# A change to a kernel

A Trainium2 kernel in raw Bass. Each change is traced through the code before it is run; then its result is given, and at the end why.

## The inputs

From the reference program:

~~~python
kernel_name = 'mk_prb_d1_jaxref_r8_002e7b'
_drawn_inputs = setup_inputs
def setup_inputs(seed: int=0):
    np.random.seed(seed)
    _w = jnp.asarray
    def _L0_attn_setup():
        import jax, jax.numpy as jnp
        import numpy as np
        D_MODEL = 512
        N_Q = 32
        N_KV = 8
        HD = 128
        SLIDE = 64
        def _gqa_swa_attention(q, k, v, slide):
            B, Hq, N, D = q.shape
            Hkv = k.shape[1]
            G = Hq // Hkv
            qg = q.reshape(B, Hkv, G, N, D)
            scale = 1.0 / jnp.sqrt(jnp.asarray(D, q.dtype))
            s = jnp.einsum('bhgnd,bhmd->bhgnm', qg, k) * scale
            i = jnp.arange(N)[:, None]
            j = jnp.arange(N)[None, :]
            mask = j <= i
            if slide > 0:
                mask = mask & (i - j < slide)
            s = jnp.where(mask[None, None, None], s, jnp.asarray(-jnp.inf, s.dtype))
            p = jax.nn.softmax(s, axis=-1)
            o = jnp.einsum('bhgnm,bhmd->bhgnd', p, v)
            return o.reshape(B, Hq, N, D)
        key = jax.random.key(seed)
        ks = jax.random.split(key, 5)
        std = 0.01
        x = jax.random.normal(ks[0], (2, 256, D_MODEL), dtype=jnp.float32)
        wq = jax.random.normal(ks[1], (N_Q * HD, D_MODEL), dtype=jnp.float32) * std
        wk = jax.random.normal(ks[2], (N_KV * HD, D_MODEL), dtype=jnp.float32) * std
        wv = jax.random.normal(ks[3], (N_KV * HD, D_MODEL), dtype=jnp.float32) * std
        wo = jax.random.normal(ks[4], (D_MODEL, N_Q * HD), dtype=jnp.float32) * std
        return {'x': x, 'wq': wq, 'wk': wk, 'wv': wv, 'wo': wo}
    _L0_attn_in = _L0_attn_setup()
    def _L0_ffn_setup():
        import jax, jax.numpy as jnp
        import numpy as np
        TOP_K = 2
        key = jax.random.key(seed)
        k0, k1, k2 = jax.random.split(key, 3)
        B, S, D, H, E = (4, 256, 512, 512, 8)
        sc = 1.0 / np.sqrt(D).astype(np.float32)
        x = jax.random.normal(k0, (B, S, D), dtype=jnp.float32)
        W_gate = jax.random.normal(k1, (D, E), dtype=jnp.float32) * sc
        b_gate = jnp.zeros((E,), dtype=jnp.float32)
        W_e = jax.random.normal(k2, (E, D, H), dtype=jnp.float32) * sc
        b_e = jnp.zeros((E, H), dtype=jnp.float32)
        return {'x': x, 'W_gate': W_gate, 'b_gate': b_gate, 'W_e': W_e, 'b_e': b_e}
    _L0_ffn_in = _L0_ffn_setup()
    _d = {'L0_attn_x': _L0_attn_in['x'], 'L0_attn_wq': _L0_attn_in['wq'], 'L0_attn_wk': _L0_attn_in['wk'], 'L0_attn_wv': _L0_attn_in['wv'], 'L0_attn_wo': _L0_attn_in['wo'], 'L0_ffn_W_gate': _L0_ffn_in['W_gate'], 'L0_ffn_b_gate': _L0_ffn_in['b_gate'], 'L0_ffn_W_e': _L0_ffn_in['W_e'], 'L0_ffn_b_e': _L0_ffn_in['b_e']}
    _x0 = _d['L0_attn_x']
    _d['L0_attn_x'] = jax.random.normal(jax.random.fold_in(jax.random.key(seed), 1), (2, 512, 512), dtype=_x0.dtype)
    del _x0
    return _d
def setup_inputs(seed=0):
    import zlib
    import numpy as np
    out = dict(_drawn_inputs(seed))
    spreads = {'L0_ffn_b_gate': (0.0, 0.1), 'L0_ffn_b_e': (0.0, 0.1)}
    factors = {'L0_attn_wq': 8.0, 'L0_attn_wk': 8.0, 'L0_attn_wv': 3.003, 'L0_attn_wo': 2.969}
    for name, (base, spread) in spreads.items():
        noise = np.random.default_rng([zlib.crc32(name.encode()), seed]).standard_normal(out[name].shape)
        drawn = base * np.exp(spread * noise) if base else spread * noise
        out[name] = jnp.asarray(drawn.astype(out[name].dtype))
    for name, factor in factors.items():
        out[name] = (out[name] * factor).astype(out[name].dtype)
    return out
~~~

## The kernel

This version passes the check below. Parts that the changes do not touch are left out, as marked.

~~~python
import concourse.bass as bass
from concourse import mybir
from contextlib import ExitStack
P = 128
NB, NTOK, DM = 2, 512, 512
ROWS = NB * NTOK
T = ROWS // P
TB = NTOK // P
KC = DM // P
HD = 128
HG = 4
G = 8
E = 8
W = 64
NJ = NTOK // W
KCOLS = W + NTOK
MT = 24
MP = MT // G
NEG = -3.0e38
EPS = 1e-5
ITEM = [("k", 0), ("v", 0), ("q", 0), ("t", 0), ("q", 1), ("t", 1), ("q", 2), ("q", 3)]
NI = len(ITEM)
# ... lines 23 to 31 left out
SLOT = {"e0a": 0, "e0b": 1, "o0": 2, "o1": 3, "e1a": 0, "e1b": 1, "kv": 2, "q0": 3, "q1": 0, "e2a": 1, "e2b": 2}
FIRST = ["kv", "q0", "q1"]
# ... lines 34 to 37 left out
def split_count(g, name, last=False):
    return NF + g * NC + chunks_of(last).index(name) + 1
def arrived(g, name, last=False):
    slot = SLOT[name]
    ahead = sum(SLOT[c] == slot for c in FIRST)
    a_pass = sum(SLOT[c] == slot for c in CHUNKS)
    order = chunks_of(last)
    return 16 * ahead + g * (16 * a_pass) + 16 * sum(SLOT[c] == slot for c in order[:order.index(name) + 1])
def build(nc, x, wq, wkv, wo, wg, bg, we, be, out):
    fp32, f32r, bf16 = mybir.dt.float32, mybir.dt.float32r, mybir.dt.bfloat16
    u32, i32 = mybir.dt.uint32, mybir.dt.int32
    ALU = mybir.AluOpType
    ACT = mybir.ActivationFunctionType
    AX = mybir.AxisListType
# ... lines 52 to 58 stand in the diff
        def sb(name, shape, dt=fp32):
            return ctx.enter_context(nc.sbuf_tensor(name, shape, dt))
        def pair(name, shape):
            return sb(name + "_hi", shape, f32r), sb(name + "_lo", shape, f32r)
        def sem(name):
            return ctx.enter_context(nc.semaphore(name))
# ... lines 65 to 69 left out
        stage = sb("stage", [P, 4, 1024])
# ... lines 71 to 74 left out
        ring = sb("ring", [P, 4, DM])
        pr = ring[:, 0:2, :].rearrange("p b (c n) -> p b c n", c=4)
        xg = ring[:, 2:4, :]
        pT = pair("pT", [P, 2, HG, W])
        oT = pair("oT", [P, HG, P])
        xgT = pair("xgT", [P, KC, P])
        acc = sb("acc", [P, T, DM])
        y = sb("y", [P, DM])
        be_b = sb("be_b", [P, DM])
        ident = sb("ident", [P, P])
# ... lines 85 to 89 left out
        stats = be_b[:, 192:240].rearrange("p (t n) -> p t n", n=6)
        mv = sb("mv", [P, T, 2])
        ve, sd, rs, tmp = (sb(n, [P, T]) for n in ("ve", "sd", "rs", "tmp"))
# ... lines 93 to 99 left out
        iota_t = sb("iota_t", [P, MT])
        steps = sb("steps", [P, 8])
        before = be_b[:, 256:320].rearrange("p (e f) -> p e f", f=E)
        lg = be_b[:, 0:64].rearrange("p (t e) -> p t e", e=E)
        top = be_b[:, 64:128].rearrange("p (t n) -> p t n", n=8)
        topi = be_b[:, 128:192].bitcast(u32).rearrange("p (t n) -> p t n", n=8)
        topf = sb("topf", [P, T, 2])
# ... lines 107 to 119 stand in the diff
        cmp_n = scratch[:, 384:448].rearrange("p (e j) -> p e j", j=8)
# ... lines 121 to 126 stand in the diff
            return ctx.enter_context(nc.psum_tensor(name, [P, 512], fp32))
        p_item = [bank("p_item0"), bank("p_item1")]
        p_s = [bank("p_s0"), bank("p_s1")]
        p_pt, p_o, p_out, p_y = bank("p_pt"), bank("p_o"), bank("p_out"), bank("p_y")
        p_ln = [p_pt, p_o]
        x_in = [sem(f"x_in{i}") for i in range(T)]
        small_in = sem("small_in")
        w_in = [sem(f"w_in{i}") for i in range(4)]
        w_hi, w_split = sem("w_hi"), sem("w_split")
        be_in = sem("be_in")
        consts, wg_done, pool_chain, dve_chain = sem("consts"), sem("wg_done"), sem("pool_chain"), sem("dve_chain")
        cleared = sem("cleared")
        ln_var, ln_sd, ln_xn = sem("ln_var"), sem("ln_sd"), sem("ln_xn")
        ln_t, ln_hi, ln_lo = sem("ln_t"), sem("ln_hi"), sem("ln_lo")
        xn_kept = [sem(f"xn_kept{i}") for i in range(4)]
# ... lines 142 to 148 stand in the diff
        pt_mm, pt_hi, pt_lo = sem("pt_mm"), sem("pt_hi"), sem("pt_lo")
        o_mm, o_hi, o_lo = sem("o_mm"), sem("o_hi"), sem("o_lo")
        out_mm, out_acc = sem("out_mm"), sem("out_acc")
        idx_done = sem("idx_done")
        xg_in = [sem("xg_in0"), sem("xg_in1")]
        x_mm, x_hi, x_lo = sem("x_mm"), sem("x_hi"), sem("x_lo")
        y_mm, y_bias, y_relu = sem("y_mm"), sem("y_bias"), sem("y_relu")
        y_added = sem("y_added")
        summed, stored = sem("summed"), sem("stored")
        def F(a):
            return a.bitcast(fp32)
        def nth(g, half, i):
            return g * (2 * NI) + half * NI + i
        def items_in(step, last):
            return ([(1, i) for i in ITEMS_1.get(step, [])]
                    + [(2, i) for i in ITEMS_0.get(step, []) if not last])
        def unit(g, u):
            return FREE + g * T + u
        def tile(g, c):
            return FREE + g * MP + c
# ... lines 169 to 192 stand in the diff
                    s = SLOT[name]
                    prev = [c for c in order[:n] if SLOT[c] == s]
                    sp.wait_ge(w_split, split_count(g, prev[-1], last) if prev else NF + g * NC)
                    if name[0] == "e":
                        c, half = int(name[1]), "ab".index(name[2])
# ... lines 198 to 200 left out
                        sp.dma_start(stage[:, s, :], src).then_inc(w_in[s], 16)
                        if half == 1:
                            sp.wait_ge(y_bias, tile(g, c))
                            sp.dma_start(be_b[:, :], be[bass.ds(e, 1), :].rearrange("o n -> (o n)").partition_broadcast(P)
                                         ).then_inc(be_in, 16)
                    else:
                        sp.dma_start(stage[:, s, :], att[name](g + 1 if name in FIRST else g)).then_inc(w_in[s], 16)
# ... lines 208 to 217 left out
            sp.wait_ge(stored, 16 * T)
        @block.gpsimd
        def _(pool):
            pool.sem_inc(idx_done, FREE)
            chain = [0]
            def link(ins):
                chain[0] += 1
                ins.then_inc(pool_chain, 1)
                pool.wait_ge(pool_chain, chain[0])
            def select(a, op, fill, base, pattern, mult):
                link(nc.gpsimd.affine_select(out=a, in_=a, compare_op=op, fill=fill, base=base,
                                             pattern=pattern, channel_multiplier=mult))
            def iota(a, pattern, base, mult):
                nc.gpsimd.iota(a, pattern=pattern, base=base, channel_multiplier=mult,
                               allow_small_or_imprecise_dtypes=True)
# ... lines 233 to 239 stand in the diff
            nc.gpsimd.memset(F(xgT[0])[:, :, :], 0.0).then_inc(cleared, 1)
            pool.wait_ge(cleared, 1)
            pool.wait_ge(small_in, 32)
            link(nc.gpsimd.tensor_copy(xgT[0][:, :, 0:E], wg_f[:, :, :]))
            nc.gpsimd.tensor_tensor(xgT[0][:, :, E:2 * E], wg_f[:, :, :], F(xgT[0])[:, :, 0:E],
                                    ALU.subtract).then_inc(wg_done, 1)
            for b in range(NB):
                nc.gpsimd.memset(F(kT[0])[:, b, 0:W], 0.0)
                nc.gpsimd.memset(F(kT[1])[:, b, 0:W], 0.0)
            nc.gpsimd.memset(vT[:, 0:W], 0.0)
# ... lines 250 to 256 stand in the diff
            link(nc.gpsimd.memset(before[:, :, :], 1.0))
            select(before[:, :, :], ALU.is_gt, 0.0, 0, [[1, E], [-1, E]], 0)
            nc.gpsimd.tensor_tensor(carry[:, 0:1], iota_e[:, 0:1], iota_e[:, 0:1], ALU.add).then_inc(consts, 1)
            carried = [0]
# ... lines 261 to 266 left out
            def lo(name, count):
                pool.wait_ge(w_hi, count)
                hi_ap, lo_ap = halves[name]
                nc.gpsimd.tensor_tensor(lo_ap, stage[:, SLOT[name], :], F(hi_ap), ALU.subtract).then_inc(w_split, 1)
            def held():
                carried[0] = carried[0] % (3 * MP) + 1
# ... lines 273 to 297 stand in the diff
            def gather(g, c):
                pool.wait_ge(y_added, 16 * (NZ - MP + 1) + g * (16 * MP) + 16 * c)
                pool.wait_ge(x_mm, tile(g, 0) if c < 2 else tile(g, 1))
                held()
                nc.gpsimd.tensor_copy(idx[c][:, :], slot_token[:, bass.ds(g * MP + c, 1)]).then_inc(idx_done, 1)
# ... lines 303 to 307 left out
            def add(g, c):
                pool.wait_ge(y_relu, tile(g, c) + 1)
                pool.wait_ge(y_added, 16 * NZ + g * (16 * MP) + 16 * c)
# ... lines 311 to 333 left out
        def _(act):
# ... lines 335 to 342 left out
            def hi(name, count):
                act.wait_ge(w_in[SLOT[name]], count)
                nc.scalar.copy(hi_of[name], stage[:, SLOT[name], :]).then_inc(w_hi, 1)
            def item(g, half, i):
                kind, n = ITEM[i]
                if kind == "v":
                    return
                b = half % 2
                act.wait_ge(item_mm, nth(g, half, i) + 1)
                src = p_item[i % 2]
                if kind == "k":
                    nc.scalar.copy(kT[0][:, b, W:KCOLS], src[:, :]).then_inc(item_hi, 1)
                elif kind == "q":
                    nc.scalar.copy(qT[0][:, b, :, n, :],
                                   src[:, :].rearrange("p (j q) -> p j q", j=NJ)).then_inc(item_hi, 1)
# ... lines 358 to 384 stand in the diff
                        for c in range(4):
                            e = nc.scalar.activation(pr[:, s % 2, c, :], p_s[s % 2][:, c * P:(c + 1) * P], ACT.Exp,
                                                     bias=nmax[:, s % 2, c:c + 1], scale=1.0,
                                                     accum_out=rsum[:, s % 2, c:c + 1])
                        e.then_inc(p_exp, 1)
# ... lines 390 to 405 stand in the diff
                        act.wait_ge(y_added, 16 * NZ + g * (16 * MP) + 16 * c)
                        nc.scalar.activation(y[:, :], p_y[:, :], ACT.Relu, scale=0.5).then_inc(y_relu, 1)
                    if 1 <= s <= T:
                        act.wait_ge(o_mm, unit(g, s))
                        nc.scalar.copy(oT[0][:, :, :].rearrange("p h (j q) -> p j h q", j=2),
                                       p_o[:, :].rearrange("p (j h q) -> p j h q", j=2, h=HG)).then_inc(o_hi, 1)
                    if s in (2, 4):
                        act.wait_ge(y_mm, tile(g, s // 2))
# ... lines 414 to 423 left out
        def _(dve):
            for signal in (s_read, s_max, p_inv, p_norm, pt_lo, o_lo, out_acc, x_lo, y_bias):
                dve.sem_inc(signal, FREE)
            chain = [0]
            def link(ins):
                chain[0] += 1
                ins.then_inc(dve_chain, 1)
                dve.wait_ge(dve_chain, chain[0])
            def item(g, half, i):
                kind, n = ITEM[i]
                b = half % 2
                src = p_item[i % 2]
                if kind == "v":
                    dve.wait_ge(item_mm, nth(g, half, i) + 1)
                    nc.vector.tensor_copy(vT[:, W:KCOLS], src[:, :]).then_inc(item_out, 1)
                    return
                dve.wait_ge(item_hi, g * (2 * NH) + half * NH + HI_COUNT[i])
                if kind == "k":
                    nc.vector.tensor_tensor(kT[1][:, b, W:KCOLS], src[:, :], F(kT[0])[:, b, W:KCOLS],
                                            ALU.subtract).then_inc(item_out, 1)
                elif kind == "q":
                    nc.vector.tensor_tensor(qT[1][:, b, :, n, :], src[:, :].rearrange("p (j q) -> p j q", j=NJ),
                                            F(qT[0])[:, b, :, n, :], ALU.subtract).then_inc(item_out, 1)
                else:
# ... lines 448 to 495 stand in the diff
                dve.wait_ge(xn_kept[s], 16 * (T // 4))
            dve.wait_ge(ln_t, T)
            n_tk = 2 * T
            def over(a, n, m):
                return a.unsqueeze(2).to_broadcast([P, n, m])
            def row(a, n, m):
                return a.unsqueeze(1).to_broadcast([P, n, m])
            link(nc.vector.tensor_tensor(is_top, row(iota_e[:, :], n_tk, E),
                                         over(topf[:, :, :].rearrange("p t k -> p (t k)"), n_tk, E), ALU.is_equal))
# ... lines 505 to 534 stand in the diff
                        dve.wait_ge(s_mm, unit(g, s + 1))
                        for jj in range(2):
                            kind = 0 if s % TB == 0 and jj == 0 else 1
                            half = p_s[s % 2][:, jj * 256:jj * 256 + 256].rearrange("p (c n) -> p c n", c=2)
                            ins = nc.vector.scalar_tensor_tensor(
                                half, half, SCALE, mask[:, kind:kind + 1, :].to_broadcast([P, 2, P]),
                                ALU.mult, ALU.add)
                        ins.then_inc(s_read, 1)
# ... lines 543 to 548 stand in the diff
                    if s < T:
                        dve.wait_ge(p_exp, unit(g, s + 1))
                        nc.vector.reciprocal(rinv[:, :], rsum[:, s % 2, :]).then_inc(p_inv, 1)
                        dve.wait_ge(p_inv, unit(g, s + 1))
                        nc.vector.tensor_tensor(pr[:, s % 2, :, :], pr[:, s % 2, :, :], over(rinv[:, :], 4, P),
                                                ALU.mult).then_inc(p_norm, 1)
                    for half, i in mine[1:]:
                        item(g, half, i)
                    if s in X_STEP:
                        dve.wait_ge(x_hi, tile(g, X_STEP[s]) + 1)
                        nc.vector.tensor_tensor(xgT[1][:, :, :].rearrange("p k c -> p (k c)"), p_y[:, :],
                                                F(xgT[0])[:, :, :].rearrange("p k c -> p (k c)"),
                                                ALU.subtract).then_inc(x_lo, 1)
                    if s in Y_STEP:
                        c = Y_STEP[s]
# ... lines 564 to 574 stand in the diff
                        nc.vector.tensor_tensor(acc[:, u, :], p_out[:, :], acc[:, u, :], ALU.add).then_inc(out_acc, 1)
                    if 1 <= s <= T:
                        dve.wait_ge(o_hi, unit(g, s))
                        nc.vector.tensor_tensor(oT[1][:, :, :].rearrange("p h (j q) -> p j h q", j=2),
                                                p_o[:, :].rearrange("p (j h q) -> p j h q", j=2, h=HG),
                                                F(oT[0])[:, :, :].rearrange("p h (j q) -> p j h q", j=2),
                                                ALU.subtract).then_inc(o_lo, 1)
# ... lines 582 to 584 left out
            for t in range(T):
                dve.wait_ge(x_in[t], 32)
                dve.wait_ge(out_acc, unit(G - 1, t + 1))
                nc.vector.tensor_tensor(acc[:, t, :], acc[:, t, :], y_in[:, t, :], ALU.add).then_inc(summed, 1)
        @block.tensor
        def _(pe):
            for signal in (s_mm, pt_mm, o_mm, out_mm, x_mm, y_mm):
                pe.sem_inc(signal, FREE)
            def product(out_ap, terms):
                n = 0
                for (ah, al), (bh, bl) in terms:
                    for a, b in ((ah, bh), (ah, bl), (al, bh)):
                        n += 1
                        ins = nc.tensor.matmul(out_ap, a, b, start=(n == 1), stop=(n == 3 * len(terms)))
# ... lines 599 to 602 left out
            def item(g, half, i, last=False):
                kind, n = ITEM[i]
                b = half % 2
                dst = p_item[i % 2]
                if i == 0 and half != 1:
                    pe.wait_ge(w_split, 1 if half == 0 else split_count(g, "kv"))
                if i == 2 and half != 1:
                    pe.wait_ge(w_split, NF if half == 0 else split_count(g, "q1"))
                if half != 0 or i >= 2:
                    pe.wait_ge(item_out, nth(g, half, i - 1))
                if kind == "t":
                    for c in range(4):
                        j = n * 4 + c
                        ins = nc.tensor.transpose(dst[:, c * P:(c + 1) * P], vT[:, j * W:j * W + P], ident[:, :])
                else:
                    w, m = {"k": (w_kv, 0), "v": (w_kv, 1), "q": (w_q, n)}[kind]
# ... lines 619 to 626 stand in the diff
                for k in range(KC):
# ... lines 628 to 649 stand in the diff
                nc.tensor.matmul(p_out[:, (t + 1) * E:T * E], ones[:, :],
                                 member[:, t:t + 1, :].to_broadcast([P, n, E]), start=(t == 0), stop=False,
                                 skip_group_check=True)
            nc.tensor.matmul(p_out[:, 0:T * E], below[:, :], member[:, :, :].rearrange("p t e -> p (t e)"),
                             start=False, stop=True, skip_group_check=True)
            for t in range(T):
# ... lines 656 to 663 stand in the diff
                        b, t = divmod(s, TB)
                        pe.wait_ge(item_out, nth(g, 1 + b, 0))
                        pe.wait_ge(p_exp, unit(g, max(s - 1, 0)))
                        if s == 0:
                            pe.wait_ge(consts, 1)
                        for c in range(4):
                            j, hp = 2 * t + c // 2, c % 2
                            ins = product(p_s[s % 2][:, c * P:(c + 1) * P],
# ... lines 672 to 677 stand in the diff
                        c = X_STEP[s]
                        buf = XG_BUF[c]
                        per = XG_BUF.count(buf)
                        pe.wait_ge(xg_in[buf], g * (16 * per) + 16 * (XG_BUF[:c].count(buf) + 1))
                        pe.wait_ge(y_relu, tile(g, c))
                        for k in range(KC):
                            ins = nc.tensor.transpose(p_y[:, k * P:(k + 1) * P], xg[:, buf, k * P:(k + 1) * P],
                                                      ident[:, :])
                        ins.then_inc(x_mm, 1)
                    if s in Y_STEP:
                        c = Y_STEP[s]
# ... lines 689 to 701 stand in the diff
                            pe.wait_ge(w_split, split_count(g, "o1", last))
                        pe.wait_ge(o_lo, unit(g, u + 1))
                        pe.wait_ge(out_acc, unit(g, u))
                        product(p_out[:, :], [(cut(oT, A, h, A), cut(w_o, A, h, A)) for h in range(HG)]
                                ).then_inc(out_mm, 1)
                    if 1 <= s <= T:
                        u = s - 1
                        b, t = divmod(u, TB)
                        pe.wait_ge(pt_lo, unit(g, u + 1))
                        pe.wait_ge(o_lo, unit(g, u))
                        for jj in range(2):
                            ins = product(p_o[:, jj * 256:(jj + 1) * 256],
                                          [(cut(v, A, b * NJ + 2 * t + jj, A), cut(pT, A, jj, A, A))])
                        ins.then_inc(o_mm, 1)
# ... lines 716 to 745 left out
~~~

## The check

Each version is built for the chip and then run in the instruction-level simulator with its race detector on. The run must end, and the outputs must be finite and agree with the reference within bounds. A version can fail by a data race, a semaphore race, a deadlock, NaN or inf, wrong values, a read of memory that it has not written, or a refusal by the build. The simulator fills memory that was never written with NaN and refuses most reads of bytes that still belong to an earlier tile. The race detector takes semaphore waits and drains, with what follows from them, as order. Queue order serves between TensorE's matmuls and transposes, except in the row-tile case below; on another engine it does not order a compute instruction's write after an earlier compute instruction's read, whatever the distance. It also counts as data races, when nothing orders them, two engines on one PSUM bank and 32-partition quadrant, reads included; two matmuls from different row tiles of one tiling mode into one bank and quadrant; and two Pool instructions in which different Q7 cores both read or both write the same 16 partitions, the cores being counted from each operand's start partition. A wait on an engine's compute instruction covers its earlier compute instructions. Most reads of SBUF or PSUM bytes last written under another tensor's name are refused, padding included.

## Change 1, to the kernel above

~~~diff
--- before.py
+++ after.py
@@ -52,7 +52,6 @@
     SCALE = float(HD) ** -0.5
     xn_rows = nc.dram_tensor("xn_rows", (ROWS + P, DM), fp32, kind="Internal").ap()
     y_rows = nc.dram_tensor("y_rows", (ROWS + P, DM), fp32, kind="Internal").ap()
-    table = nc.dram_tensor("slot_tokens", (P * MT, 1), i32, kind="Internal").ap()
     NZ = 3
     ctx = ExitStack()
     with ctx:
@@ -107,13 +106,14 @@
         tiles_e, tile0, tile1 = (sb(n, [P, E]) for n in ("tiles_e", "tile0", "tile1"))
         expert_f = sb("expert_f", [P, MT])
         expert = sb("expert", [P, MT], i32)
-        rank, rtile, rfull, rpos = (sb(n, [P, 2 * T]) for n in ("rank", "rtile", "rfull", "rpos"))
-        slot = sb("slot", [P, 2 * T], u32)
-        token = sb("token", [P, T], i32)
-        no_token = sb("no_token", [P, MT], i32)
+        rank, rtile, rfull, pos, in_tile, off = (sb(n, [P, 2 * T]) for n in
+                                                 ("rank", "rtile", "rfull", "pos", "in_tile", "off"))
+        base_t = sb("base_t", [P, 2 * T])
+        lane = sb("lane", [P, 1])
+        lane_rows = sb("lane_rows", [P, 1])
         slot_token = sb("slot_token", [P, MT], u32)
         idx = [sb(f"idx{c}", [P, 1], u32) for c in range(MP)]
-        scratch = ring[:, 0:2, :].rearrange("p b n -> p (b n)")
+        scratch = ring[:, :, :].rearrange("p b n -> p (b n)")
         is_top = scratch[:, 0:128].rearrange("p (a e) -> p a e", e=E)
         prod = scratch[:, 128:256].rearrange("p (a e) -> p a e", e=E)
         cmp_q = scratch[:, 256:368].rearrange("p (a j) -> p a j", j=7)
@@ -121,6 +121,10 @@
         prod_e = scratch[:, 448:512].rearrange("p (e f) -> p e f", f=E)
         cmp_t = scratch[:, 512:704].rearrange("p (i e) -> p i e", e=E)
         prod2 = scratch[:, 704:832].rearrange("p (a e) -> p a e", e=E)
+        is_tile = scratch[:, 1024:1408].rearrange("p (a i) -> p a i", i=MT)
+        row_parts = scratch[:, 1408:1792].bitcast(bf16).rearrange("p (a h i) -> p a h i", h=2, i=MT)
+        iota_p = be_b[:, 352:480]
+        is_lane = stage[:, 1, :].bitcast(bf16).rearrange("p (a n) -> p a n", n=P)
         lgT = stage[:, 1, :]
         y_in = stage[:, :, :].rearrange("p s (t n) -> p (s t) n", n=DM)
         def bank(name):
@@ -142,7 +146,7 @@
         pad_kept = sem("pad_kept")
         lgT_mm, lgT_out, lg_mm, lg_read = sem("lgT_mm"), sem("lgT_out"), sem("lg_mm"), sem("lg_read")
         member_done, rank_mm, routed = sem("member_done"), sem("rank_mm"), sem("routed")
-        table_clear, table_done, table_in = sem("table_clear"), sem("table_done"), sem("table_in")
+        lanes_done, table_mm, table_done = sem("lanes_done"), sem("table_mm"), sem("table_done")
         item_mm, item_hi, item_out = sem("item_mm"), sem("item_hi"), sem("item_out")
         s_mm, s_read, s_max = sem("s_mm"), sem("s_read"), sem("s_max")
         p_exp, p_inv, p_norm = sem("p_exp"), sem("p_inv"), sem("p_norm")
@@ -169,24 +173,23 @@
         block = ctx.enter_context(nc.Block())
         @block.sync
         def _(sp):
+            att = {"kv": lambda g: wkv[g, :, :], "q0": lambda g: wq[g, :, 0:1024], "q1": lambda g: wq[g, :, 1024:2048],
+                   "o0": lambda g: wo[g, :, 0:1024], "o1": lambda g: wo[g, :, 1024:2048]}
             for t in range(T):
                 sp.dma_start(acc[:, t, :], x[t * P:(t + 1) * P, :]).then_inc(x_in[t], 16)
+                if t == TB - 1:
+                    sp.dma_start(stage[:, SLOT["kv"], :], att["kv"](0)).then_inc(w_in[SLOT["kv"]], 16)
             sp.dma_start(wg_f[:, :, :], wg.rearrange("(k p) e -> p k e", p=P)).then_inc(small_in, 16)
             sp.dma_start(bg_b[:, :], bg.partition_broadcast(P)).then_inc(small_in, 16)
-            att = {"kv": lambda g: wkv[g, :, :], "q0": lambda g: wq[g, :, 0:1024], "q1": lambda g: wq[g, :, 1024:2048],
-                   "o0": lambda g: wo[g, :, 0:1024], "o1": lambda g: wo[g, :, 1024:2048]}
-            for c in FIRST:
+            for c in FIRST[1:]:
                 sp.dma_start(stage[:, SLOT[c], :], att[c](0)).then_inc(w_in[SLOT[c]], 16)
             sp.wait_ge(cleared, 1)
             sp.dma_start(xn_rows[ROWS:ROWS + P, :], y[:, :]).then_inc(pad_kept, 16)
-            sp.dma_start(table.rearrange("(p i) o -> p (i o)", p=P), no_token[:, :]).then_inc(table_clear, 16)
             for t in range(T):
                 sp.wait_ge(ln_xn, t + 1)
                 sp.dma_start(xn_rows[t * P:(t + 1) * P, :], ring[:, t % 4, :]).then_inc(xn_kept[t % 4], 16)
-            sp.wait_ge(table_done, 16 * 2 * T)
-            sp.dma_start(slot_token[:, :], table.rearrange("(p i) o -> p (i o)", p=P).bitcast(u32)).then_inc(table_in, 16)
-            sp.wait_ge(lg_read, 1)
             sp.wait_ge(routed, 1)
+            sp.wait_ge(table_mm, 1)
             def a_pass(g, last):
                 order = chunks_of(last)
                 for n, name in enumerate(order):
@@ -233,7 +236,10 @@
             link(nc.gpsimd.memset(ident[:, :], 0.0))
             select(ident[:, :], ALU.not_equal, 1.0, 0, [[-1, P]], 1)
             nc.gpsimd.memset(y[:, :], 0.0)
-            iota(no_token[:, :], [[0, MT]], ROWS, 1)
+            iota(lane[:, :], [[0, 1]], 0, 1)
+            iota(lane_rows[:, :], [[0, 1]], ROWS, 1)
+            iota(base_t[:, :], [[P, T], [0, 2]], -ROWS, 0)
+            iota(iota_p, [[1, P]], 0, 0)
             link(nc.gpsimd.memset(fold[:, :], 0.0))
             select(fold[:, :], ALU.not_equal, 1.0, 0, [[-1, E]], 1)
             select(fold[:, :], ALU.not_equal, 1.0, -E, [[-1, E]], 1)
@@ -250,7 +256,6 @@
             iota(iota_e[:, :], [[1, E]], 0, 0)
             iota(iota_t[:, :], [[1, MT]], 0, 0)
             iota(steps[:, :], [[P, 8]], 0, 0)
-            iota(token[:, :], [[P, T]], 0, 1)
             link(nc.gpsimd.memset(ones[:, :], 1.0))
             link(nc.gpsimd.memset(below[:, :], 1.0))
             select(below[:, :], ALU.is_gt, 0.0, 0, [[1, P]], -1)
@@ -273,25 +278,19 @@
                 n = carried[0]
                 nc.gpsimd.tensor_tensor(carry[:, n:n + 1], iota_e[:, 0:1], iota_e[:, 0:1], ALU.add)
             lo("kv", 1)
-            lo("q0", 2)
             link(nc.gpsimd.memset(mask[:, :, :], 0.0))
             for half in range(2):
                 m = mask[half * W:(half + 1) * W, :, :]
                 select(m, ALU.is_gt, NEG, 0, [[0, 2], [1, P]], -1)
                 select(m, ALU.is_ge, NEG, W, [[0, 2], [-1, P]], 1)
             link(nc.gpsimd.memset(mask[:, 0, 0:W], NEG))
+            lo("q0", 2)
             lo("q1", 3)
             y_parts = y_rows.rearrange("(z n p) d -> z p n d", z=NZ, p=P)
             for z in range(NZ):
                 nc.gpsimd.dma_start(y_parts[z, :, :, :], y[:, :].unsqueeze(1).to_broadcast([P, (ROWS + P) // P // NZ, DM])
                                     ).then_inc(y_added, 16)
-            pool.wait_ge(table_clear, 16)
-            pool.wait_ge(routed, 1)
-            for t in range(T):
-                for k in range(2):
-                    nc.gpsimd.indirect_dma_start(table, bass.IndirectOffsetOnAxis(ap=slot[:, 2 * t + k:2 * t + k + 1], axis=0),
-                                                 token[:, t:t + 1], None).then_inc(table_done, 16)
-            pool.wait_ge(table_in, 16)
+            pool.wait_ge(table_done, 1)
             pool.wait_ge(pad_kept, 16)
             for s in range(4):
                 pool.wait_ge(xn_kept[s], 16 * (T // 4))
@@ -358,27 +357,36 @@
                 else:
                     nc.scalar.copy(v[0][:, b * NJ + 4 * n:b * NJ + 4 * n + 4, :],
                                    src[:, :].rearrange("p (j d) -> p j d", j=4)).then_inc(item_hi, 1)
-            act.wait_ge(ln_var, 1)
-            nc.scalar.activation(sd[:, :], ve[:, :], ACT.Sqrt).then_inc(ln_sd, 1)
-            hi("kv", 16)
-            for t in range(T):
+            def root(half):
+                act.wait_ge(ln_var, half + 1)
+                at = slice(half * TB, (half + 1) * TB)
+                nc.scalar.activation(sd[:, at], ve[:, at], ACT.Sqrt).then_inc(ln_sd, 1)
+            def x_hi_half(t):
                 act.wait_ge(ln_t, t + 1)
                 nc.scalar.copy(xT[0][:, :, t * P:(t + 1) * P],
                                p_ln[t % 2][:, :].rearrange("p (k c) -> p k c", k=KC)).then_inc(ln_hi, 1)
-                if t == 1:
-                    hi("q0", 16)
-                if t == 3:
-                    hi("q1", 16)
+            root(0)
+            hi("kv", 16)
+            for t in range(TB):
+                x_hi_half(t)
+            hi("q0", 16)
+            hi("q1", 16)
+            root(1)
+            item(0, 0, 0)
+            for t in range(TB, T):
+                x_hi_half(t)
+            item(0, 0, 2)
             for h in range(2):
                 act.wait_ge(lgT_mm, h + 1)
                 nc.scalar.copy(lgT[:, h * 512:(h + 1) * 512], p_s[h][:, :]).then_inc(lgT_out, 1)
-            for i in range(NI):
+            for i in range(3, NI):
                 item(0, 0, i)
             def a_pass(g, last):
-                act.wait_ge(y_mm, tile(g, 0))
-                for name in ("e0a", "e0b"):
-                    hi(name, arrived(g, name, last))
                 for s in range(STEPS):
+                    if 1 <= s <= T:
+                        act.wait_ge(pt_mm, unit(g, s))
+                        nc.scalar.copy(pT[0][:, :, :, :].rearrange("p j h q -> p (j h q)"),
+                                       p_pt[:, :]).then_inc(pt_hi, 1)
                     if s < T:
                         act.wait_ge(s_max, unit(g, s + 1))
                         act.wait_ge(pt_mm, unit(g, max(s - 1, 0)))
@@ -390,16 +398,15 @@
                     for half, i in items_in(s, last):
                         item(g, half, i)
                     if s == 0:
+                        act.wait_ge(y_mm, tile(g, 0))
+                        for name in ("e0a", "e0b"):
+                            hi(name, arrived(g, name, last))
                         act.wait_ge(out_mm, unit(g, 0))
                         for name in ("o0", "o1"):
                             hi(name, arrived(g, name, last))
                     if s in X_STEP:
                         act.wait_ge(x_mm, tile(g, X_STEP[s]) + 1)
                         nc.scalar.copy(xgT[0][:, :, :].rearrange("p k c -> p (k c)"), p_y[:, :]).then_inc(x_hi, 1)
-                    if 1 <= s <= T:
-                        act.wait_ge(pt_mm, unit(g, s))
-                        nc.scalar.copy(pT[0][:, :, :, :].rearrange("p j h q -> p (j h q)"),
-                                       p_pt[:, :]).then_inc(pt_hi, 1)
                     if s in Y_STEP:
                         c = Y_STEP[s]
                         act.wait_ge(y_bias, tile(g, c) + 1)
@@ -448,48 +455,63 @@
                     at = slice(b * NJ + 4 * n, b * NJ + 4 * n + 4)
                     nc.vector.tensor_tensor(v[1][:, at, :], src[:, :].rearrange("p (j d) -> p j d", j=4),
                                             F(v[0])[:, at, :], ALU.subtract).then_inc(item_out, 1)
-            for t in range(T):
-                dve.wait_ge(x_in[t], 16)
-                nc.vector.bn_stats(stats[:, t, :], acc[:, t, :]).then_inc(dve_chain, 1)
-                chain[0] += 1
-            dve.wait_ge(dve_chain, chain[0])
-            for t in range(T):
-                last_ins = nc.vector.bn_aggr(mv[:, t, :], stats[:, t, :])
-            link(last_ins)
-            nc.vector.tensor_scalar(ve[:, :], mv[:, :, 1], EPS, None, ALU.add).then_inc(ln_var, 1)
-            dve.wait_ge(ln_sd, 1)
-            link(nc.vector.reciprocal(rs[:, :], sd[:, :]))
-            link(nc.vector.tensor_tensor(tmp[:, :], rs[:, :], rs[:, :], ALU.mult))
-            link(nc.vector.tensor_tensor(tmp[:, :], tmp[:, :], ve[:, :], ALU.mult))
-            link(nc.vector.tensor_scalar(tmp[:, :], tmp[:, :], -0.5, 1.5, ALU.mult, ALU.add))
-            link(nc.vector.tensor_tensor(rs[:, :], rs[:, :], tmp[:, :], ALU.mult))
+            def statistics(half):
+                at = slice(half * TB, (half + 1) * TB)
+                for t in range(half * TB, (half + 1) * TB):
+                    dve.wait_ge(x_in[t], 16)
+                    nc.vector.bn_stats(stats[:, t, :], acc[:, t, :]).then_inc(dve_chain, 1)
+                    chain[0] += 1
+                dve.wait_ge(dve_chain, chain[0])
+                for t in range(half * TB, (half + 1) * TB):
+                    ins = nc.vector.bn_aggr(mv[:, t, :], stats[:, t, :])
+                link(ins)
+                nc.vector.tensor_scalar(ve[:, at], mv[:, at, 1], EPS, None, ALU.add).then_inc(ln_var, 1)
+                dve.wait_ge(ln_var, half + 1)
+                dve.wait_ge(ln_sd, half + 1)
+                link(nc.vector.reciprocal(rs[:, at], sd[:, at]))
+                link(nc.vector.tensor_tensor(tmp[:, at], rs[:, at], rs[:, at], ALU.mult))
+                link(nc.vector.tensor_tensor(tmp[:, at], tmp[:, at], ve[:, at], ALU.mult))
+                link(nc.vector.tensor_scalar(tmp[:, at], tmp[:, at], -0.5, 1.5, ALU.mult, ALU.add))
+                link(nc.vector.tensor_tensor(rs[:, at], rs[:, at], tmp[:, at], ALU.mult))
+            def xn(t):
+                if t >= 4:
+                    dve.wait_ge(ln_t, t - 3)
+                    dve.wait_ge(xn_kept[t % 4], 16)
+                nc.vector.tensor_scalar(ring[:, t % 4, :], acc[:, t, :], mv[:, t, 0:1], rs[:, t:t + 1],
+                                        ALU.subtract, ALU.mult).then_inc(ln_xn, 1)
             def xlo(t):
                 dve.wait_ge(ln_hi, t + 1)
                 at = slice(t * P, (t + 1) * P)
                 nc.vector.tensor_tensor(xT[1][:, :, at], p_ln[t % 2][:, :].rearrange("p (k c) -> p k c", k=KC),
                                         F(xT[0])[:, :, at], ALU.subtract).then_inc(ln_lo, 1)
-            for t in range(T):
-                if t >= 4:
-                    dve.wait_ge(ln_t, t - 3)
-                    dve.wait_ge(xn_kept[t % 4], 16)
-                nc.vector.tensor_scalar(ring[:, t % 4, :], acc[:, t, :], mv[:, t, 0:1], rs[:, t:t + 1],
-                                        ALU.subtract, ALU.mult).then_inc(ln_xn, 1)
-                if t >= 1:
-                    xlo(t - 1)
-            xlo(T - 1)
+            statistics(0)
+            for t in range(TB):
+                xn(t)
+            for t in range(TB):
+                xlo(t)
+            statistics(1)
+            xn(4)
+            xn(5)
             item(0, 0, 0)
+            xlo(4)
+            xn(6)
+            xlo(5)
+            xn(7)
+            item(0, 0, 1)
+            xlo(6)
+            xlo(7)
+            item(0, 0, 2)
             dve.wait_ge(lg_mm, 1)
             dve.wait_ge(small_in, 32)
             nc.vector.tensor_tensor(lg[:, :, :], p_y[:, 0:T * E].rearrange("p (t e) -> p t e", t=T),
                                     bg_b[:, :].unsqueeze(1).to_broadcast([P, T, E]), ALU.add).then_inc(lg_read, 1)
             dve.wait_ge(lg_read, 1)
             for t in range(T):
-                last_ins = nc.vector.max(top[:, t, :], lg[:, t, :])
-            link(last_ins)
-            for t in range(T):
-                last_ins = nc.vector.max_index(topi[:, t, :], top[:, t, :], lg[:, t, :])
-            link(last_ins)
-            item(0, 0, 1)
+                ins = nc.vector.max(top[:, t, :], lg[:, t, :])
+            link(ins)
+            for t in range(T):
+                ins = nc.vector.max_index(topi[:, t, :], top[:, t, :], lg[:, t, :])
+            link(ins)
             link(nc.vector.tensor_copy(topf[:, :, :], topi[:, :, 0:2]))
             dve.wait_ge(consts, 1)
             for s in range(4):
@@ -505,30 +527,39 @@
             by_k = is_top.rearrange("p (t k) e -> p t k e", k=2)
             nc.vector.tensor_tensor(member[:, :, :], by_k[:, :, 0, :], by_k[:, :, 1, :],
                                     ALU.add).then_inc(member_done, 1)
-            item(0, 0, 2)
+            item(0, 0, 3)
+            item(0, 0, 4)
             dve.wait_ge(rank_mm, 1)
             ahead = p_out[:, 0:T * E].rearrange("p (t o e) -> p t o e", t=T, o=1).to_broadcast([P, T, 2, E])
             nc.vector.tensor_tensor(prod.rearrange("p (t k) e -> p t k e", k=2), by_k, ahead, ALU.mult)
             link(nc.vector.tensor_tensor(cmp_n, over(p_out[:, T * E:T * E + E], E, 8), row(steps[:, :], E, 8), ALU.is_gt))
             nc.vector.tensor_reduce(rank[:, :], prod, AX.X, ALU.add)
             link(nc.vector.tensor_reduce(tiles_e[:, :], cmp_n, AX.X, ALU.add))
-            item(0, 0, 3)
+            nc.vector.tensor_tensor(cmp_q, over(rank[:, :], n_tk, 7), row(steps[:, 1:8], n_tk, 7), ALU.is_ge)
             link(nc.vector.tensor_tensor(prod_e, before[:, :, :], row(tiles_e[:, :], E, E), ALU.mult))
+            nc.vector.tensor_reduce(rfull[:, :], cmp_q, AX.X, ALU.add)
             link(nc.vector.tensor_reduce(tile0[:, :], prod_e, AX.X, ALU.add))
-            nc.vector.tensor_tensor(cmp_q, over(rank[:, :], n_tk, 7), row(steps[:, 1:8], n_tk, 7), ALU.is_ge)
             nc.vector.tensor_tensor(prod2, is_top, row(tile0[:, :], n_tk, E), ALU.mult)
             link(nc.vector.tensor_tensor(tile1[:, :], tile0[:, :], tiles_e[:, :], ALU.add))
             nc.vector.tensor_tensor(cmp_t, over(iota_t[:, :], MT, E), row(tile1[:, :], MT, E), ALU.is_ge)
-            nc.vector.tensor_reduce(rtile[:, :], prod2, AX.X, ALU.add)
-            link(nc.vector.tensor_reduce(rfull[:, :], cmp_q, AX.X, ALU.add))
-            item(0, 0, 4)
-            nc.vector.tensor_reduce(expert_f[:, :], cmp_t, AX.X, ALU.add)
-            link(nc.vector.scalar_tensor_tensor(rpos[:, :], rank[:, :], float(MT), rtile[:, :], ALU.mult, ALU.add))
-            nc.vector.tensor_scalar(expert[:, :], expert_f[:, :], float(E - 1), None, ALU.min)
-            nc.vector.scalar_tensor_tensor(slot[:, :], rfull[:, :], float(1 - MT * P), rpos[:, :],
-                                           ALU.mult, ALU.add).then_inc(routed, 1)
-            for i in range(5, NI):
-                item(0, 0, i)
+            link(nc.vector.tensor_reduce(rtile[:, :], prod2, AX.X, ALU.add))
+            link(nc.vector.tensor_reduce(expert_f[:, :], cmp_t, AX.X, ALU.add))
+            nc.vector.tensor_scalar(expert[:, :], expert_f[:, :], float(E - 1), None, ALU.min).then_inc(routed, 1)
+            item(0, 0, 5)
+            nc.vector.scalar_tensor_tensor(pos[:, :], rfull[:, :], float(-P), rank[:, :], ALU.mult, ALU.add)
+            link(nc.vector.tensor_tensor(in_tile[:, :], rtile[:, :], rfull[:, :], ALU.add))
+            nc.vector.tensor_tensor(is_tile, row(iota_t[:, :], n_tk, MT), over(in_tile[:, :], n_tk, MT), ALU.is_equal)
+            link(nc.vector.tensor_scalar(off[:, :], pos[:, :], -1.0, lane[:, 0:1], ALU.mult, ALU.add))
+            nc.vector.tensor_tensor(row_parts[:, :, 0, :], is_tile, over(base_t[:, :], n_tk, MT), ALU.mult)
+            nc.vector.tensor_tensor(row_parts[:, :, 1, :], is_tile, over(off[:, :], n_tk, MT), ALU.mult)
+            item(0, 0, 6)
+            nc.vector.tensor_tensor(is_lane, row(iota_p, n_tk, P), over(pos[:, :], n_tk, P), ALU.is_equal
+                                    ).then_inc(lanes_done, 1)
+            item(0, 0, 7)
+            dve.wait_ge(table_mm, 1)
+            part = p_out[:, P:P + 2 * MT]
+            link(nc.vector.tensor_scalar(expert_f[:, :], part[:, 0:MT], lane_rows[:, 0:1], None, ALU.add))
+            nc.vector.tensor_tensor(slot_token[:, :], part[:, MT:2 * MT], expert_f[:, :], ALU.add).then_inc(table_done, 1)
             def a_pass(g, last):
                 for s in range(STEPS):
                     if s < T:
@@ -543,6 +574,11 @@
                         dve.wait_ge(s_read, unit(g, s + 1))
                         nc.vector.tensor_reduce(nmax[:, s % 2, :], p_s[s % 2][:, :].rearrange("p (c n) -> p c n", c=4),
                                                 AX.X, ALU.max, negate=True).then_inc(s_max, 1)
+                    if 1 <= s <= T:
+                        dve.wait_ge(pt_hi, unit(g, s))
+                        nc.vector.tensor_tensor(pT[1][:, :, :, :].rearrange("p j h q -> p (j h q)"), p_pt[:, :],
+                                                F(pT[0])[:, :, :, :].rearrange("p j h q -> p (j h q)"),
+                                                ALU.subtract).then_inc(pt_lo, 1)
                     mine = items_in(s, last)
                     for half, i in mine[:1]:
                         item(g, half, i)
@@ -564,11 +600,6 @@
                         dve.wait_ge(y_mm, tile(g, c) + 1)
                         dve.wait_ge(be_in, g * (16 * MP) + 16 * (c + 1))
                         nc.vector.tensor_tensor(p_y[:, :], p_y[:, :], be_b[:, :], ALU.add).then_inc(y_bias, 1)
-                    if 1 <= s <= T:
-                        dve.wait_ge(pt_hi, unit(g, s))
-                        nc.vector.tensor_tensor(pT[1][:, :, :, :].rearrange("p j h q -> p (j h q)"), p_pt[:, :],
-                                                F(pT[0])[:, :, :, :].rearrange("p j h q -> p (j h q)"),
-                                                ALU.subtract).then_inc(pt_lo, 1)
                     if s >= 2:
                         u = s - 2
                         dve.wait_ge(out_mm, unit(g, u + 1))
@@ -619,8 +650,7 @@
                     ins = product(dst[:, :], [(cut(w, A, m, k, A), cut(xT, A, k, slice(b * NTOK, (b + 1) * NTOK)))
                                               for k in range(KC)])
                 ins.then_inc(item_mm, 1)
-            pe.wait_ge(cleared, 1)
-            for t in range(T):
+            def x_transposed(t):
                 pe.wait_ge(ln_xn, t + 1)
                 if t >= 2:
                     pe.wait_ge(ln_lo, t - 1)
@@ -628,22 +658,32 @@
                     ins = nc.tensor.transpose(p_ln[t % 2][:, k * P:(k + 1) * P], ring[:, t % 4, k * P:(k + 1) * P],
                                               ident[:, :])
                 ins.then_inc(ln_t, 1)
+            pe.wait_ge(cleared, 1)
+            for t in range(TB):
+                x_transposed(t)
+            pe.wait_ge(ln_lo, TB)
+            item(0, 0, 0)
+            x_transposed(4)
+            x_transposed(5)
+            item(0, 0, 1)
+            x_transposed(6)
+            x_transposed(7)
+            item(0, 0, 2)
             pe.wait_ge(wg_done, 1)
+            pe.wait_ge(ln_lo, T)
             for h in range(2):
-                pe.wait_ge(ln_lo, TB * (h + 1))
                 for k in range(KC):
                     for n, a in enumerate(xT):
                         ins = nc.tensor.matmul(p_s[h][:, :], xgT[0][:, k, :], a[:, k, h * 512:(h + 1) * 512],
                                                start=(k + n == 0), stop=(k + n == KC))
                 ins.then_inc(lgT_mm, 1)
-            item(0, 0, 0)
+            item(0, 0, 3)
             pe.wait_ge(lgT_out, 2)
             for t in range(T):
                 ins = nc.tensor.matmul(p_y[:, t * E:(t + 1) * E], lgT[:, t * P:(t + 1) * P], fold[:, :],
                                        start=True, stop=True)
             ins.then_inc(lg_mm, 1)
-            item(0, 0, 1)
-            item(0, 0, 2)
+            item(0, 0, 4)
             pe.wait_ge(member_done, 1)
             for t in range(T - 1):
                 n = T - 1 - t
@@ -656,8 +696,14 @@
                 ins = nc.tensor.matmul(p_out[:, T * E:T * E + E], ones[:, :], member[:, t, :],
                                        start=(t == 0), stop=(t == T - 1), skip_group_check=True)
             ins.then_inc(rank_mm, 1)
-            for i in range(3, NI):
+            for i in range(5, NI):
                 item(0, 0, i)
+            pe.wait_ge(lanes_done, 1)
+            for a in range(2 * T):
+                ins = nc.tensor.matmul(p_out[:, P:P + 2 * MT], is_lane[:, a, :],
+                                       row_parts[:, a, :, :].rearrange("p h i -> p (h i)"),
+                                       start=(a == 0), stop=(a == 2 * T - 1), skip_group_check=True)
+            ins.then_inc(table_mm, 1)
             def a_pass(g, last):
                 for s in range(STEPS):
                     if s < T:
@@ -672,6 +718,13 @@
                                           [(cut(qT, A, b, j, slice(2 * hp, 2 * hp + 2), A),
                                             cut(kT, A, b, slice(j * W, j * W + P)))])
                         ins.then_inc(s_mm, 1)
+                    if 1 <= s <= T:
+                        u = s - 1
+                        pe.wait_ge(p_norm, unit(g, u + 1))
+                        pe.wait_ge(pt_lo, unit(g, u))
+                        for c in range(4):
+                            ins = nc.tensor.transpose(p_pt[:, c * P:(c + 1) * P], pr[:, u % 2, c, :], ident[:, :])
+                        ins.then_inc(pt_mm, 1)
                     for half, i in items_in(s, last):
                         item(g, half, i)
                     if s in X_STEP:
@@ -689,13 +742,6 @@
                         pe.wait_ge(w_split, split_count(g, f"e{c}b", last))
                         pe.wait_ge(x_lo, tile(g, c) + 1)
                         product(p_y[:, :], [(cut(xgT, A, k, A), cut(w_e, A, k, A)) for k in range(KC)]).then_inc(y_mm, 1)
-                    if 1 <= s <= T:
-                        u = s - 1
-                        pe.wait_ge(p_norm, unit(g, u + 1))
-                        pe.wait_ge(pt_lo, unit(g, u))
-                        for c in range(4):
-                            ins = nc.tensor.transpose(p_pt[:, c * P:(c + 1) * P], pr[:, u % 2, c, :], ident[:, :])
-                        ins.then_inc(pt_mm, 1)
                     if s >= 2:
                         u = s - 2
                         if u == 0:
~~~

### Trace

1. Hunks in order.
- The DRAM `table` goes. `pos`, `in_tile`, `off`, `base_t`, `lane` and `lane_rows` are added, and `scratch` now spans all of `ring`.
- New views: `is_tile`, `row_parts` (ring slots 2-3), `iota_p` (in `be_b`), `is_lane` (stage slot 1).
- Semaphores `lanes_done`, `table_mm`, `table_done` replace three.
- SP loads kv earlier, and waits `table_mm` where it waited `table_done` and `lg_read`.
- Pool gains four iotas, moves `lo("q0")` after the mask, drops the scatter and waits `table_done`.
- ACT, DVE and PE run layer norm in halves, interleaved with items 0-2.
- DVE and PE build the table by matmul into `p_out[:, 128:176]`.
- In `a_pass` the pT stage moves earlier on three engines, and `hi(e0a/e0b)` moves into step 0.

2. Shapes. `is_tile` is 384 fp32 = 16×24. `row_parts` is 384 fp32 = 768 bf16 = 16×2×24. `is_lane` is 1024 fp32 = 2048 bf16 = 16×128. `iota_p` at 352:480 clears `before` (256:320) and `stats` (192:240). Each table matmul takes two bf16 SBUF operands and writes 48 fp32 columns of one bank. Both readers of `part` take a single PSUM tensor input, as the Trainium skill's page "PSUM — Partial Sum Buffer" requires of VectorE.

3. Values. Is bf16 exact here? `base_t` = 128t − 1024 is a multiple of 128, `off` = lane − pos lies in −127..127, and `is_lane` is 0 or 1, so all three are exact. Take token t=3, p=5 with rank 130: rfull=1, pos=2, base=−640, off=3. On partition 2 the result is −640 + `lane_rows` 1026 + 3 = 389 = 3·128+5. An empty slot gives 1024+lane, the old `no_token` value. Each (tile, pos) holds one token, and `start=(a == 0)` opens the group, so the sums have one non-zero term.

4. First writers. `lane`, `lane_rows`, `base_t` and `iota_p` are written on Pool ahead of the `consts` increment. `dve.wait_ge(consts, 1)` stands before all their readers. The views are written and read under the names `ring`, `stage` and `be_b`.

5. DVE against itself.
- `cmp_q` reads `rank` behind `link(tiles_e)`, and `rfull` reads `cmp_q` behind `link(prod_e)`.
- `rtile` reads `prod2` behind `link(tile1)`, and `expert_f` reads `cmp_t` behind `link(rtile)`.
- `off` reads `pos` behind `link(in_tile)`, and `row_parts` reads `is_tile` and `off` behind `link(off)`.
- `expert_f` is rewritten after `expert` read it. `link(in_tile)` lies between them, and its wait covers the earlier read.
- `slot_token` reads the new `expert_f` behind its link.
- In `statistics`, the halves of `ve`, `sd`, `rs` and `tmp` are disjoint, and `ve` is read after `ln_var`.

6. Reused memory.
- Ring slots 2-3 last held xn(6), xn(7). DVE waits `xn_kept[s]` for 32 and `ln_t` for 8 before any scratch write. Gathers into `xg` follow `pool.wait_ge(table_done, 1)`, which follows DVE's `table_mm` wait, so PE's reads of `row_parts` are over.
- Stage slot 1 held `lgT`. DVE has waited `lg_mm`, itself behind `lgT_out` 2. The e0b load and the `be_b` load sit behind `sp.wait_ge(table_mm, 1)`, which follows `lanes_done`. That chain covers what the removed `lg_read` wait protected, and the `iota_p` read too.
- Bank `p_out`: DVE's reads of columns 0:72 precede `lanes_done`, which PE waits on before writing. The next PE write, at s=2, waits `o_lo` for `unit(0, 1)`, an increment of a DVE instruction later than the `slot_token` add.

7. Can the prologue deadlock?
- PE transposes 2 and 3 need `ln_lo` 1 and 2. DVE issues xn(0..3) with no wait, then xlo(0), xlo(1).
- `statistics(1)` needs `ln_sd` 2. ACT's `root(1)` sits behind `hi("q0")` and `hi("q1")`, which wait only on DMAs that SP issues before any wait.
- Item 0: PE waits `ln_lo` 4, covering xT columns 0:512, and `w_split` 1. ACT copies after `root(1)`, DVE subtracts after xn(5).
- Transposes 4 to 7 need (`ln_xn`, `ln_lo`) = (5,3), (6,4), (7,5), (8,6). DVE's order xlo4, xn6, xlo5, xn7 supplies them.
- Item 2 waits `w_split` NF and `item_out` 1. Item 3 waits `item_out` 2, the `vT` copy. Item 4 waits 3.
- DVE reaches `member_done` before its item 3. PE items 5, 6, 7 need `item_out` 4, 5, 6, and DVE gives 4 and 5 before `rank_mm` and 6 after `routed`.
- `lanes_done` follows DVE item 6, and PE issues item 7 before waiting on it.
No cycle appears.

8. Pool move. The mask's last write is linked, and `w_split` 2 and 3 now both follow it. PE item 2 waits NF, and DVE reads `mask` after `s_mm`. The order kv, q0, q1 keeps `w_hi` counts 1, 2, 3.

9. The pT stage in `a_pass`. Can ACT overwrite `pT[0]` while PE still reads it? At step s ACT waits `pt_mm` for `unit(g, s)`. Those transposes follow the o product of step s−1 in PE's queue, and a wait on them covers it. At s=1 the earlier reader is step 8 of the pass before. DVE's `pT[1]` write waits `pt_hi`, which inherits that order and separates ACT from DVE on `p_pt`. PE rewrites `p_pt` behind `pt_lo` `unit(g, u)`. At s=5 (u=4) it needs `p_norm` 5 and `pt_lo` 4, both from DVE step 4. At s=8 (u=7) it needs `p_norm` 8 and `pt_lo` 7, from step 7. ACT's copy depends on PE's opening of step s, and DVE's subtract on ACT's opening, so every new dependence points backward.

10. `hi(e0a/e0b)` keeps `act.wait_ge(y_mm, tile(g, 0))`, and the order e0a, e0b, o0, o1 is unchanged. Exp 0 and the step-0 items, now ahead of it, need scores and `item_mm`, and no printed wait ties those to an e0 split. `ITEMS_0`, `ITEMS_1`, `X_STEP` and Pool's pass order are left out.

11. Weighing. No fault was found in counts, ordering, shapes or values. The riskiest new access is DVE's `is_lane` write into stage slot 1 and PE's read of it before the e0b load. `dve.wait_ge(lg_mm, 1)` closes it on one side and `sp.wait_ge(table_mm, 1)` on the other. The remaining risk lies in the unprinted step tables and in builder checks on the bf16 and u32 outputs. The version is expected to pass.

Verdict before the run: it passes the check (chance of passing: 80 in 100).

### Result

The version failed with a semaphore race.

~~~text
SemaphoreRace: Pool (I-3055) waits for semaphore $168 y_added >= 16, which can be met by Pool (I-430) (incremented it to 16) and also by Pool (I-432) (incremented it to 48): on hardware the wait may pass after either.
~~~

## Trying a fix

The message names three bulk writes. The loop over `z` issues NZ = 3 zero-fill DMAs of `y_rows` with no wait between them, each adding 16 to `y_added`: 16, 32, 48. The first gather waits for 16·(NZ−MP+1) = 16 at g = 0, c = 0. I-430 reaches 16 and I-432 reaches 48, and nothing orders I-432 after I-430 or after that wait. The change removed the scatters issued behind the fills and the waits `table_clear` and `table_in`; their completion likely settled the fills first. `pool.wait_ge(table_done, 1)` now comes from DVE and settles none of the three fills. A repair can fix the order of the three increments before `gather`. A wait inside the loop does so for the thresholds 16, 32 and 48 alike, and leaves the counts of `gather` and `add` alone.

~~~diff
--- before.py
+++ after.py
@@ -291,4 +291,5 @@
                 nc.gpsimd.dma_start(y_parts[z, :, :, :], y[:, :].unsqueeze(1).to_broadcast([P, (ROWS + P) // P // NZ, DM])
                                     ).then_inc(y_added, 16)
+                pool.wait_ge(y_added, 16 * (z + 1))
             pool.wait_ge(table_done, 1)
             pool.wait_ge(pad_kept, 16)
~~~

Each fill is issued only after the one before it has reached its full 16, so no later increment can stand in for an earlier one, and all 48 are known before the first gather. The adds come later on Pool. The new waits rest only on fills already issued, so they bring no cycle and need no memory. The remaining risk is a second fault behind this one, in the unprinted step tables or in another order that the removed scatters supplied. Chance of passing: 84 in 100.

The patched version passed the check.

The run confirms that ordering the three fills ends the race and that the check finds no other fault behind it; the patched version was not run on a chip. "The message names three bulk writes" is false: it names two increments, to 16 and to 48. The patch cures the race but adds more order than needed: `gather` does not need the fills apart, and their overlap with each other is given up. That the scatters settled the fills was, as said there, only likely.

## Why change 1 failed

The message applies this rule to DMAs in flight on one semaphore: an increment that a wait does not count must be ordered after the wait or after the increments that the wait counts. The wait for 16 counts one fill, and the other fills were ordered after neither. A wait for the full 48 counts all three, so their order among themselves does not matter to it. The Trainium skill's page "DMA: Bandwidth & Descriptors" agrees for DMAs in flight on one semaphore.

The same fill loop and `gather` wait stand in the passing kernel. There Pool first waited on `table_in`, behind sixteen later Pool scatters. That page says all 16 engines post a SWDGE completion, each after its earlier writes, which likely fixed the count at 48.

By the printed lines only the checker objects: `add` and ACT's write of `y` wait for 48 themselves at g=0. The end of `gather` is left out, and a chip was not run.

The trace in hindsight. No step visited `y_added`. Step 1 noted that Pool "drops the scatter and waits `table_done`" but never listed what left with it: the waits on `table_clear`, `routed` and `table_in`, and the order that the scatter DMAs likely gave by standing behind the zeroing DMAs in Pool's queue.

Step 6 wrote "Gathers into `xg` follow `pool.wait_ge(table_done, 1)`" and tested that wait only for ring slots 2-3. It never asked whether a DVE-signalled wait gives Pool every order that the DMA-signalled chain had given.

The evidence was printed. The `for z in range(NZ)` loop stands directly above the removed block, and the first line of `gather` evaluates to 16 and 32 for c=0 and c=1 at g=0, both below 48.

Step 11's "No fault was found in counts, ordering, shapes or values" reports a search that missed a printed ordering fault. Its statement that the remaining risk lies in the unprinted step tables and in builder checks is false, and so is its expectation of a pass. The patched version passed with the table arithmetic of steps 2 and 3 untouched.

To carry over. When a change removes DMAs from a queue, or replaces a wait that rested on them with a compute engine's signal, list the earlier DMAs of that queue that may now be in flight. Evaluate every later wait on their semaphore at the first trip, and treat a threshold below the full total as a semaphore race unless something else orders those increments.
